# A change to a kernel

A Trainium2 kernel in raw Bass. Each change is traced through the code before it is run; then its result is given, and at the end why.

## The inputs

From the reference program:

~~~python
kernel_name = 'mk_recurrent_d2_jaxref_r8_9a9610'
~~~

The reference program's inputs, by name, type and shape:

~~~text
L0_attn_x: float32 [8, 512, 128]
L0_attn_W_dq: float32 [64, 128]
L0_attn_W_uq: float32 [128, 64]
L0_attn_W_dkv: float32 [64, 128]
L0_attn_W_uk: float32 [128, 64]
L0_attn_W_uv: float32 [128, 64]
L0_attn_W_o: float32 [128, 128]
L0_ffn_w1: float32 [8, 128, 64]
L0_ffn_b1: float32 [8, 64]
L0_ffn_w2: float32 [8, 64, 128]
L0_ffn_b2: float32 [8, 128]
L0_ffn_centroids: float32 [8, 128]
L0_ffn_w_route: float32 [8, 128]
L1_attn_Wk: float32 [64, 128]
L1_attn_bk: float32 [64]
L1_attn_Wv: float32 [128, 128]
L1_attn_bv: float32 [128]
L1_attn_Wq: float32 [64, 128]
L1_attn_bq: float32 [64]
L1_attn_gamma: float32 [128]
L1_attn_beta: float32 [128]
L1_ffn_weight: float32 [128, 128]
~~~

## The kernel

This version passes the check below. Parts that the changes do not touch are left out, as marked.

~~~python
from contextlib import ExitStack
import concourse.bass as bass
from concourse import mybir
ALU = mybir.AluOpType
ACT = mybir.ActivationFunctionType
F32 = mybir.dt.float32
BF16 = mybir.dt.bfloat16
AX_X = mybir.AxisListType.X
P = 128
HEADS, HD = 16, 8
EXPERTS, HID = 8, 64
DS = 64
VK = 128 + DS
LR = 0.01
LN_EPS = 1e-5
NORM_EPS = 1e-12
NEG = -1e30
PARTS = 3
QUAD = 32
STACK_DMAS, WRITE_DMAS = 4, 6
# ... lines 21 to 26 stand in the diff
UNITS = 10
ONES = 1 + 0x3F80 / 2 ** 23
LEVELS = 7
SQ = 32
IN_SQUARE = 4
A_PIECES = ("xnt", "q", "k", "logits", "gt", "m_rows0", "h0", "h1", "h2", "h3", "v", "gb0", "gb1", "gb2", "gb3", "m_rows1", "out")
C0_PIECES = ("c_xn2t", "c_kt", "c_vk", "c_gram", "lev_a1", "lev_a2", "lev_a3", "lev_a4", "lev_a5", "lev_a6",
             "lev_d1", "lev_d2", "lev_d3", "lev_d4", "lev_d5", "c_u0", "c_u1", "c_u2", "c_u3", "c_r1", "c_r2", "c_r3", "c_y0", "c_y1", "c_y2")
# ... lines 35 to 71 left out
PLAN_SECOND = ("load_x", "ln1_stats", "ln1_rstd", "ln1_norm", "xnt", "q", "k", "stacks0", "stacks1")
PLAN_NEXT = ("rn", "logits", "gates", "gate_norm", "gt", "h0", "h1", "h2", "h3", "gelu", "v", "m_parts0", "m_rows0", "m_parts1")
PLAN_OLDER = ("c_u3", "c_y3", "c_out")
PLAN_CURRENT = ("gb0", "gb1", "gb2", "gb3", "out", "pv0", "pv1", "pv2", "yt", "x1", "m_rows1", "zero_state")
SEQUENCES = 8
class SecondLayer:
    TILES3, TILES2 = 10, 5
    def __init__(self, tiles3, tiles2, vk, squares, small, banks):
# ... lines 80 to 83 left out
        self.diag, self.inv_sq, self.invT_sq, self.a_sq = (squares4[:, n, :].rearrange("p (i c) -> p i c", c=SQ) for n in range(4))
# ... lines 85 to 91 left out
class Seq:
    def __init__(self, c):
        self.c, self.parity = c, c % 2
    def count(self, per, k):
        return self.c * per + k
def head_of(grp, hh):
    return FH * (grp // FILLS) + FILLS * hh + grp % FILLS
def iteration(second, nxt, cur, prev, older, plan=PLAN):
    for step in range(1 + max(at[0] for at in plan)):
        for u in range(UNITS):
            if step < GROUPS:
                yield "unit", (cur, nxt, step, u)
            for name in plan.get((step, u), []):
# ... lines 105 to 110 left out
                of = second if name in PLAN_SECOND else nxt if name in PLAN_NEXT else \
                    cur if name in PLAN_CURRENT or name.startswith("last:") else older if name in PLAN_OLDER else prev
                name = name.removeprefix("last:").removeprefix("prev:")
                if of is not None:
                    yield name, (of, step) if name in ("pv0", "pv1") else (of, step - 1) if name in ("pv2", "yt") else (of,)
# ... lines 116 to 125 left out
def numbers(pieces, last_apart=False):
    table, count = {}, [0, 0]
    for piece, at in schedule():
        if piece in pieces:
            own = int(last_apart and at[0].c == SEQUENCES - 1)
            table[at[0].c, piece] = count[own]
            count[own] += 1
# ... lines 133 to 135 left out
def after(eng, sem, value):
    if value > 0:
        eng.wait_ge(sem, value)
def two_layers(nc, x_in, W_dq, W_uq, W_dkv, W_uk, W_uv, W_o, w1_in, b1_in, w2_in, b2_in, cent_in, route_in,
               Wk_in, bk_in, Wv_in, bv_in, Wq_in, bq_in, gamma_in, beta_in, sign_in, out):
    SEQS, TOK, D = x_in.shape
    NT = TOK // P
# ... lines 143 to 146 left out
    with ExitStack() as ctx:
        def sb(name, shape, dt=F32):
            return ctx.enter_context(nc.sbuf_tensor(name, shape, dt))
# ... lines 150 to 153 left out
        ps_s = psum("ps_s", [P, 2, 512])
        ps_e = psum("ps_e", [P, 2, 512])
# ... lines 156 to 160 left out
        identb = sb("identb", [P, P], BF16)
        negmask = sb("negmask", [P, P], BF16)
        eye_sq = sb("eye_sq", [P, SQ])
        low_sq = sb("low_sq", [P, SQ])
        up_sq = sb("up_sq", [P, IN_SQUARE, SQ])
        strict = sb("strict", [P, P])
        pick = sb("pick", [MAXROW, NC, P], BF16)
# ... lines 168 to 173 stand in the diff
        uqT = sb("uqT", [QL, P])
        oT = sb("oT", [P, P])
        wqeT = sb("wqeT", [P, P])
        keffT = sb("keffT", [KVL, P])
        veff = sb("veff", [KVL, P])
        w_q = sb("w_q", [P, P])
        w_k = sb("w_k", [P, P])
# ... lines 181 to 192 left out
        b2p = sb("b2p", [MAXROW, PARTS, P], BF16)
# ... lines 194 to 204 left out
        qst = [sb(f"qst{p}", [P, HEADS, TOK], BF16) for p in range(2)]
        kst = [sb(f"kst{p}", [P, HEADS, TOK], BF16) for p in range(2)]
        vaug = sb("vaug", [P, NT, HEADS, 32])
# ... lines 208 to 212 left out
        xnT = [sb(f"xnT{p}", [P, TOK]) for p in range(2)]
# ... lines 214 to 216 left out
        parts = [sb(n, [P, PARTS, TOK], BF16) for n in ("qparts", "kparts")]
        rest = [xn[:, :, :].rearrange("p i d -> p (i d)"), sb("krest", [P, TOK])[:, :]]
# ... lines 219 to 229 left out
        gparts = sb("gparts", [P, NT, PARTS, QUAD], BF16)
        gT = sb("gT", [MAXROW, TOK], BF16)
        hid = sb("hid", [P, NC, TOK])
        tG = sb("tG", [P, TOK])
        cand = sb("cand", [P, NT, HEADS, 3])
        nm = sb("nm", [P, NT, HALF_HEADS])
        nmrest = sb("nmrest", [P, NT, HALF_HEADS])
        mparts = sb("mparts", [P, NT, PARTS, 32], BF16)
        mrow = sb("mrow", [PARTS * 32, TOK], BF16)
        prob = sb("prob", [P, UNITS, 512])
        yT = sb("yT", [P, TOK])
# ... lines 241 to 245 left out
        body = SecondLayer([tile3(sb(f"second{n}", [P, TOK])[:, :]) for n in range(SecondLayer.TILES3)],
                           [sb(f"second_flat{n}", [P, TOK])[:, :] for n in range(SecondLayer.TILES2)],
                           sb("vk", [P, NT, VK])[:, :, :], [sb(n, [P, P])[:, :] for n in ("rhs", "u_sb", "state")], small,
                           (ps_c0[:, :], ps_c1[:, :]))
        done = [t[:, 2 * n:2 * n + 2, :].bitcast(F32) for t in (qst[0], kst[0]) for n in range(HEADS // 2)]
        small = [[None, sb(f"last_{n}", shape)] for n, shape in (
            ("stats", [P, NT, 6]), ("mv", [P, NT, 2]), ("vare", [P, 2, NT]), ("rstd", [P, 2, NT]))]
        last = SecondLayer([t.rearrange("p a (x d) -> p (a x) d", d=P) for t in done[:SecondLayer.TILES3]],
                           [t.rearrange("p a c -> p (a c)") for t in done[SecondLayer.TILES3:SecondLayer.TILES3 + SecondLayer.TILES2]],
                           parts[0][:, :, :].rearrange("p r q -> p (r q)").bitcast(F32).rearrange("p (i d) -> p i d", i=NT),
                           [rest[1][:, P * n:P * n + P] for n in range(3)], small, (ps_s[:, 0, :], ps_s[:, 1, :]))
# ... lines 257 to 263 stand in the diff
        s_filled s_emptied e_filled e_emptied
        stats0 stats1 mv0 mv1 var0 var1 rstd0 rstd1 norm0 norm1 norm2
        ss_ready ssm_ready rn_ready hi_ready mid_ready parts_ready
        cos_ready top_ready keep_ready dlt_ready ex_ready gm_ready gsum_ready grec_ready gate_ready
        ghi_ready grest_ready gmid_ready gparts_ready gelu_ready tg_ready
        nm_ready mhi_ready mrest_ready mmid_ready mparts_ready
        rden_ready attg_ready x1_ready y3_filled early_ready sy_ready
        diag_ready dtmp_ready inv1_ready invt_ready pair_ready blocks_ready turned_ready tf_ready syg_ready out_ready""".split()
        S = {n: sem(n) for n in names}
        second_names = """c0_filled c0_emptied c1_filled c1_emptied stats1 mv1 var1 rstd1 norm1 norm2
        diag_ready dtmp_ready inv1_ready invt_ready pair_ready blocks_ready turned_ready tf_ready syg_ready out_ready stored""".split()
        body.S = S
        last.S = {n: sem("last_" + n) for n in second_names}
# ... lines 277 to 281 left out
        def half(t, lv, a):
            return t[:, :, :].rearrange("p i (n a w) -> p i n a w", a=2, w=1 << lv)[:, :, :, a, :]
        def half_bank(bank, lv, a):
            return bank[:, :].rearrange("p (i n a w) -> p i n a w", i=NT, a=2, w=1 << lv)[:, :, :, a, :]
        def bcast(ap, axis, n):
            ap = ap.unsqueeze(axis)
            shape = list(ap.shape)
            shape[axis] = n
            return ap.to_broadcast(shape)
        def run(pieces):
            for name, at in schedule():
                if name in pieces:
                    pieces[name](*at)
# ... lines 295 to 306 left out
        zero_loads = [(b2f[QUAD * r + EXPERTS * n:QUAD * r + EXPERTS * (n + 1), :], b2_in) for r in range(PARTS) for n in range(PARTS)] + [
# ... lines 308 to 313 left out
        def _(sp):
            sp.dma_start(xn[:, :, :], x_view[0]).then_inc(S["x_loaded"], 16)
            for dst, src in q_loads:
                sp.dma_start(dst, src).then_inc(S["q_loaded"], 16)
            for dst, src in k_loads:
                sp.dma_start(dst, src).then_inc(S["k_loaded"], 16)
            sp.dma_start(att[:, :, :], x_view[1]).then_inc(S["second_loaded"], 16)
            sp.wait_ge(S["small_zeroed"], 1)
            for dst, src in zero_loads + loads:
                sp.dma_start(dst, src).then_inc(S["loaded"], 16)
            def dram(view, b):
                return view[b.c]
            def load_residual(b):
                after(sp, S["x1_ready"], b.count(1, 0))
                sp.dma_start(x_res[:, :, :], dram(x_view, b)).then_inc(S["res_loaded"], 16)
            def load_x(b):
# ... lines 330 to 336 stand in the diff
                    sp.dma_start(to.rearrange("d h q -> h d q"), parts[n][:, r, :]).then_inc(S["scratch_written"], 16)
            def load_stacks(b, half):
                heads = slice(HALF_HEADS * half, HALF_HEADS * (half + 1))
                span = slice(HALF_HEADS * TOK * half, HALF_HEADS * TOK * (half + 1))
                loaded = S[f"stack_loaded{half}_{b.parity}"]
                after(sp, S["e_filled"], b.count(GROUPS * UNITS, GROUPS * UNITS * (half - 3) // 2))
                sp.wait_ge(S["scratch_written"], 16 * b.count(WRITE_DMAS, WRITE_DMAS))
# ... lines 344 to 353 stand in the diff
                sp.dma_start(max_scratch, mrow[:, :]).then_inc(S["mscratch_written"], 16)
                sp.wait_ge(S["mscratch_written"], b.count(32, 16 * half + 16))
# ... lines 356 to 361 stand in the diff
                sp.wait_ge(S["ones_ready"], 1)
                for p in range(2):
                    sp.dma_start(kst[p][PAIRS:SROWS, :, :], bcast(ones_bf[:, :], 1, HEADS)).then_inc(S["ones_loaded"], 16)
            def c_out(b):
                r, o = second_layer(b)
                if b.c == SEQS - 1:
                    return store_last(b, slice(NT - 1, NT), 2)
                sp.wait_ge(r.S["out_ready"], o.count(1, 1))
                sp.dma_start(dram(out_view, b), r.out_sb[:, :, :]).then_inc(r.S["stored"], 16)
            def store_last(b, tiles, n):
                sp.wait_ge(last.S["out_ready"], n)
                sp.dma_start(dram(out_view, b)[:, tiles, :], last.out_sb[:, tiles, :]).then_inc(last.S["stored"], 16)
            run({"gb0": load_residual, "load_x": load_x, "q": lambda b: write_parts(b, 0), "k": lambda b: write_parts(b, 1),
                     "stacks0": lambda b: load_stacks(b, 0), "stacks1": lambda b: load_stacks(b, 1),
                     "m_rows0": lambda b: m_rows(b, 0), "m_rows1": lambda b: m_rows(b, 1), "late_loads": load_late, "c_out": c_out,
                     "early_out": lambda b: store_last(b, slice(0, NT - 1), 1)})
            sp.wait_ge(body.S["stored"], 16 * (SEQS - 1))
            sp.wait_ge(last.S["stored"], 32)
        @block.gpsimd
        def _(pool):
            g = nc.gpsimd
            steps = [0]
            def chain(ins):
                steps[0] += 1
                ins.then_inc(S["mask_step"], 1)
                pool.wait_ge(S["mask_step"], steps[0])
# ... lines 388 to 390 left out
            g.memset(halfpow[:, :, :], -0.5).then_inc(S["small_zeroed"], 1)
# ... lines 392 to 394 left out
            chain(g.tensor_copy(identb[:, :], ident[:, :]))
            g.memset(body.state, 0.0).then_inc(S["const_ready"], 1)
            chain(g.memset(ones_row[:, :], 1.0))
            g.memset(ones_bf[:, :], 1.0).then_inc(S["ones_ready"], 1)
            def constants():
                chain(g.memset(negmask[:, :], 0.0))
                chain(g.affine_select(out=negmask[:, :], in_=negmask[:, :], compare_op=ALU.is_ge, fill=NEG, base=0,
                                      pattern=[[-1, P]], channel_multiplier=1))
                for n, t in enumerate((wkT[:, 0:DS], wqT[:, 0:DS])):
                    g.memset(t, 0.0).then_inc(S["const_ready"], 1)
                    pool.wait_ge(S["const_ready"], n + 2)
# ... lines 406 to 408 left out
                g.memset(gT[:, :], 0.0).then_inc(S["const_ready"], 1)
# ... lines 410 to 413 left out
            def masks():
                chain(g.memset(vaug[:, :, :, :], 0.0))
                for odd in range(FILLS):
                    chain(g.memset(vaug[:, :, odd:HEADS:FILLS, FW * odd + HD:FW * odd + HD + 1], 1.0))
                chain(g.memset(pick[:, :, :], 0.0))
                for r in range(PARTS):
                    chain(g.affine_select(out=pick[:, :, :].rearrange("p c (a f) -> p c a f", a=2),
                                          in_=pick[:, :, :].rearrange("p c (a f) -> p c a f", a=2),
                                          compare_op=ALU.not_equal, fill=1.0, base=-EXPERTS * r,
# ... lines 423 to 428 stand in the diff
                full = body.hn
                low = full[:, 0, :].rearrange("p (n a) -> p n a", a=2)[:, :, 0]
                chain(g.memset(full[:, :, :], 0.0))
                chain(g.memset(low, 1.0))
                chain(g.affine_select(out=low, in_=low, compare_op=ALU.is_equal, fill=0.0, base=-1,
                                      pattern=[[-2, P // 2]], channel_multiplier=1))
                for n in range(P // SQ):
                    sq = slice(SQ * n, SQ * n + SQ)
# ... lines 437 to 448 left out
                for n in range(P // SQ):
                    sq = slice(SQ * n, SQ * n + SQ)
# ... lines 451 to 473 left out
            def token_norms(b):
# ... lines 475 to 477 left out
                after(pool, S["norm1"], NT * (b.c - 1))
                after(pool, S["cos_ready"], b.count(1, 0))
                g.tensor_tensor(rn[:, :], ssm[:, :], halfpow[:, 0, :], ALU.pow).then_inc(S["rn_ready"], 1)
            def gates(b):
                pool.wait_ge(S["gate_ready"], b.count(1, 1))
                def rows(n):
                    return gparts[:, :, :, EXPERTS * n:EXPERTS * (n + 1)]
                g.tensor_copy(rows(0), bcast(gate[:, :, :], 2, PARTS)).then_inc(S["ghi_ready"], 1)
# ... lines 486 to 488 left out
                g.tensor_copy(rows(1), bcast(grest[:, :, :], 2, PARTS)).then_inc(S["gmid_ready"], 1)
                pool.wait_ge(S["gmid_ready"], b.count(1, 1))
                g.tensor_tensor(rows(2), bcast(grest[:, :, :], 2, PARTS), rows(1), ALU.subtract).then_inc(S["gparts_ready"], 1)
            def m_parts(b, half):
                H = HALF_HEADS
                pool.wait_ge(S["nm_ready"], b.count(2, half + 1))
                if half:
# ... lines 496 to 499 left out
                pool.wait_ge(S["mhi_ready"], b.count(2, half + 1))
                g.tensor_tensor(nmrest[:, :, :], nm[:, :, :], mparts[:, :, 0, 0:H], ALU.subtract).then_inc(S["mrest_ready"], 1)
                pool.wait_ge(S["mrest_ready"], b.count(2, half + 1))
                g.tensor_copy(mparts[:, :, 1, 0:H], nmrest[:, :, :]).then_inc(S["mmid_ready"], 1)
                pool.wait_ge(S["mmid_ready"], b.count(2, half + 1))
                g.tensor_tensor(mparts[:, :, 2, 0:H], nmrest[:, :, :], mparts[:, :, 1, 0:H], ALU.subtract).then_inc(S["mparts_ready"], 1)
            def x1_piece(b):
                p = b.parity
# ... lines 508 to 515 left out
            def c_gram(b):
                r, o = second_layer(b)
                pool.wait_ge(r.S["diag_ready"], o.count(P // SQ, P // SQ))
                g.tensor_tensor(r.a_sq, r.diag, bcast(low_sq[:, :], 1, NT), ALU.mult).then_inc(r.S["dtmp_ready"], 1)
                pool.wait_ge(r.S["dtmp_ready"], o.count(1, 1))
                g.tensor_tensor(r.inv_sq, bcast(eye_sq[:, :], 1, NT), r.a_sq, ALU.subtract).then_inc(r.S["inv1_ready"], 1)
                g.tensor_tensor(r.pair_up[:, 0, :, :], r.diag, bcast(up_sq[:, 0, :], 1, NT), ALU.mult).then_inc(r.S["pair_ready"], 1)
# ... lines 523 to 525 left out
            def c_out(b):
# ... lines 527 to 536 left out
                g.tensor_tensor(r.out_sb[:, :, :], x1[b.parity][:, :, :], r.syg[:, :, :], ALU.add).then_inc(r.S["out_ready"], 1)
            def c_ffn(b):
# ... lines 539 to 545 left out
                g.tensor_tensor(last.out_sb[:, :, :], x1[b.parity][:, :, :], last.syg[:, :, :], ALU.add).then_inc(S["early_ready"], 1)
# ... lines 547 to 557 left out
        def _(pe):
            mm, tr = nc.tensor.matmul, nc.tensor.transpose
            pe.wait_ge(S["const_ready"], 1)
            done = [0]
            def prep(ins):
                done[0] += 1
                ins.then_inc(S["prep_pe"], 1)
            def ready(n):
                pe.wait_ge(S["prep_out"], n)
            def before_maxima():
                pe.wait_ge(S["const_ready"], 4)
                keep_busy(4)
            def keep_busy(n):
                for _ in range(n):
                    mm(ps_e[:, 1, :].rearrange("p (a c) -> p a c", c=P), identb[:, :], bcast(identb[:, :], 1, 4), start=True, stop=True,
                       skip_group_check=True)
# ... lines 574 to 589 left out
            def prepare():
                pe.wait_ge(S["loaded"], LOADED)
# ... lines 592 to 612 left out
            def settle():
                pe.wait_ge(S["masks_ready"], 2)
                pe.wait_ge(S["ones_loaded"], 32)
                ready(PREP_OUT)
            def a_fill(b, n):
                after(pe, S["a_emptied"], A_NUMBER[b.c, n])
            def c0_fill(b, n):
                r, o = second_layer(b)
                after(pe, r.S["c0_emptied"], C0_NUMBER[b.c, n])
            def c1_fill(b, n):
                r, o = second_layer(b)
                after(pe, r.S["c1_emptied"], C1_NUMBER[b.c, n])
            def tok(i):
                return slice(i * P, (i + 1) * P)
            def xnt(b):
                a_fill(b, "xnt")
                pe.wait_ge(S["norm0"], b.count(NT, NT))
                for i in range(NT):
                    last = tr(ps_a[:, tok(i)], x_tile(b)[:, i, :], ident[:, :])
# ... lines 632 to 634 left out
            def qk(b, n):
                bank = ps_a
                if b.c == 0 and n == 1:
                    bank = ps_v
# ... lines 639 to 641 left out
                mm(bank[:, :], (w_q, w_k)[n][:, :], xnT[b.parity][:, :], start=True, stop=True).then_inc(S["a_filled"], 1)
                if b.c + n in (1, 2) and b.c < 2:
                    keep_busy(4)
            def v(b):
# ... lines 646 to 648 left out
                for i in range(NT):
                    last = mm(ps_a[:, tok(i)], xnT[b.parity][:, tok(i)], w_v[:, :], start=True, stop=True)
                last.then_inc(S["a_filled"], 1)
            def logits(b):
                a_fill(b, "logits")
                for i in range(NT):
                    last = mm(ps_a[:, 16 * i:16 * i + 16], xnT[b.parity][:, tok(i)], rwT[:, :], start=True, stop=True)
                last.then_inc(S["a_filled"], 1)
            def gt(b):
                a_fill(b, "gt")
                pe.wait_ge(S["gparts_ready"], b.count(1, 1))
                for i in range(NT):
                    last = tr(ps_a[:, :].bitcast(BF16)[0:MAXROW, tok(i)],
                              gparts[:, i, :, :].rearrange("p r e -> p (r e)"), identb[:, :])
                last.then_inc(S["a_filled"], 1)
            def h(b, c):
                a_fill(b, f"h{c}")
                mm(ps_a[:, :], w1s[:, 2 * c:2 * c + 2, :].rearrange("p e f -> p (e f)"), xnT[b.parity][:, :], start=True, stop=True)\
# ... lines 667 to 669 left out
            def gb(b, c):
                a_fill(b, f"gb{c}")
                mm(ps_a[:, :], pick[:, c, :], gT[:, :], start=True, stop=True).then_inc(S["a_filled"], 1)
            def out_piece(b):
                a_fill(b, "out")
                pe.wait_ge(S["b2_ready"], PARTS)
                for i in range(NT):
                    for c in range(NC):
                        mm(ps_a[:, tok(i)], hid[:, c, tok(i)], w2s[:, c, :], start=(i == 0 and c == 0), stop=False,
                           skip_group_check=True)
                    last = mm(ps_a[:, tok(i)], gT[:, tok(i)], b2s[:, :], start=False, stop=True, skip_group_check=True)
                last.then_inc(S["a_filled"], 1)
            def m_rows(b, half):
                a_fill(b, f"m_rows{half}")
                pe.wait_ge(S["mparts_ready"], b.count(2, half + 1))
                for i in range(NT):
                    last = tr(ps_a[:, :].bitcast(BF16)[0:PARTS * 32, tok(i)],
                              mparts[:, i, :, :].rearrange("p r h -> p (r h)"), identb[:, :])
                last.then_inc(S["a_filled"], 1)
            def unit(cur, nxt, grp, u):
                if nxt is not None:
                    s_unit(nxt, grp, u)
                if cur is not None:
                    e_unit(cur, grp, u)
                else:
                    keep_busy(1)
            def e_unit(b, grp, u):
                q, k = qst[b.parity], kst[b.parity]
                bank = u % 2
                after(pe, S["e_emptied"], b.count(GROUPS * UNITS, UNITS * grp + u - 1))
                if grp % 2 == 0 and u == 0:
# ... lines 701 to 731 stand in the diff
                if piece == 0:
                    after(pe, S["v_emptied"], b.count(2 * FILLS, 2 * (grp // FILLS)))
                    if grp == 0:
                        pe.wait_ge(S["v_ready"], b.count(1, 1))
                        pe.wait_ge(S["a_emptied"], A_NUMBER[b.c, "v"] + 1)
                pe.wait_ge(S["e_emptied"], b.count(GROUPS * UNITS, UNITS * grp + (4, 8, 10)[piece]))
                for j, u0, at in (((0, 0, 0),), ((1, 4, 0), (3, 4, 384)), ((2, 8, 0),))[piece]:
                    for hh in range(GH):
                        u, o = (u0 + hh, at) if j != 2 else (u0 + hh // 2, 256 * (hh % 2))
                        last = mm(ps_v[32 * hh:32 * hh + 32, P * j:TOK], vaug[:, j, head_of(grp, hh), :],
                                  prob[:, u, o:o + TOK - P * j], start=(j == 0 and grp % FILLS == 0),
                                  stop=(j == 2 and grp % FILLS == FILLS - 1), skip_group_check=True)
                last.then_inc(S["pv_used"], 1)
            def yt(b, grp):
                if grp % FILLS < FILLS - 1:
                    return
                pe.wait_ge(S["v_emptied"], b.count(2 * FILLS, 2 * (grp // FILLS) + 1))
                for i in range(NT):
                    last = tr(ps_v[:, tok(i)], yT[:, tok(i)], ident[:, :])
                last.then_inc(S["yt_filled"], 1)
            def c_xn2t(b):
# ... lines 753 to 755 left out
                for i in range(NT):
                    last = tr(r.ps_c0[:, tok(i)], r.xn2[:, i, :], ident[:, :])
                last.then_inc(r.S["c0_filled"], 1)
            def c_ht(b):
# ... lines 760 to 762 left out
                for i in range(NT):
                    last = tr(r.ps_c1[:, tok(i)], r.hn[:, i, :], ident[:, :])
                last.then_inc(r.S["c1_filled"], 1)
            def c_kt(b):
# ... lines 767 to 769 left out
                mm(r.ps_c0[:, :], wkT[:, :], r.hT[:, :], start=True, stop=True).then_inc(r.S["c0_filled"], 1)
            def c_qt(b):
                r, o = second_layer(b)
                c1_fill(b, "c_qt")
                mm(r.ps_c1[:, :], wqT[:, :], r.hT[:, :], start=True, stop=True).then_inc(r.S["c1_filled"], 1)
            def c_vk(b):
                r, o = second_layer(b)
                for bank, fill, filled, n in ((r.ps_c0, c0_fill, "c0_filled", "c_vk"), (r.ps_c1, c1_fill, "c1_filled", "c_vk")):
                    fill(b, n)
                    for m in range(2):
                        i = m if bank is r.ps_c0 else 2 + m
                        last = mm(bank[:, VK * m:VK * (m + 1)], r.hT[:, tok(i)], wvk[:, :], start=True, stop=True)
                    last.then_inc(r.S[filled], 1)
            def c_gram(b):
                r, o = second_layer(b)
                c0_fill(b, "c_gram")
                for i in range(NT):
                    last = mm(r.ps_c0[:, tok(i)], r.kT[:, tok(i)], r.kT[:, tok(i)], start=True, stop=True)
                last.then_inc(r.S["c0_filled"], 1)
                c1_fill(b, "c_gram")
                for i in range(NT):
                    last = mm(r.ps_c1[:, tok(i)], r.kT[:, tok(i)], r.qT[:, tok(i)], start=True, stop=True)
                last.then_inc(r.S["c1_filled"], 1)
            def squares(bank, lhsT, rhs, at):
                for i in range(NT):
                    for row, col in at:
                        last = mm(bank[SQ * col:SQ * col + SQ, SQ * i:SQ * i + SQ], lhsT(row, col, i), rhs[SQ * row:SQ * row + SQ, i, :],
                                  start=True, stop=True, skip_group_check=True)
# ... lines 798 to 801 left out
            H = 2 * SQ
            def lev_a(b, lv):
# ... lines 804 to 813 left out
                else:
                    pe.wait_ge(r.S["blocks_ready"], blocks_moved(b))
                    pe.wait_ge(r.S["turned_ready"], o.count(P // SQ, P // SQ))
                    for i in range(NT):
                        last = mm(r.ps_c0[H:P, H * i:H * i + H], r.gram[0:H, i, H:P], r.inv_lo[0:H, i, :], start=True, stop=True,
                                  skip_group_check=True)
# ... lines 820 to 823 left out
            def lev_d(b, lv):
# ... lines 825 to 837 left out
                else:
                    for i in range(NT):
                        last = mm(r.ps_c1[0:H, H * i:H * i + H], r.a_hi[H:P, i, :], r.invT[H:P, i, H:P], start=True, stop=True,
                                  skip_group_check=True)
# ... lines 842 to 854 left out
            def c_r(b, c):
                r, o = second_layer(b)
                c0_fill(b, f"c_r{c}")
                mm(r.ps_c0[:, 0:P], r.kT[:, tok(c)], r.state[:, :], start=True, stop=True).then_inc(r.S["c0_filled"], 1)
# ... lines 859 to 868 left out
            def c_y(b, c):
# ... lines 870 to 873 left out
                if c < NT - 1:
                    mm(r.ps_c0[:, 0:P], r.vk[:, c, VK - P:VK], r.u_sb[:, :], start=True, stop=True).then_inc(r.S["c0_filled"], 1)
# ... lines 876 to 897 left out
        def _(act):
# ... lines 899 to 903 left out
            def prep(n, dst, src, scale=None):
                act.wait_ge(S["prep_pe"], n)
                (copy(dst, src) if scale is None else nc.scalar.mul(dst, src, scale)).then_inc(S["prep_out"], 1)
# ... lines 907 to 916 left out
            def prepare():
                act.wait_ge(S["loaded"], LOADED)
                act.wait_ge(S["route_loaded"], 16)
                act.wait_ge(S["cent_rn_ready"], 1)
                nc.scalar.mul(rw[0:EXPERTS, :], nat["cent"][:, :], cent_rn[:, 1:2]).then_inc(S["prep_out"], 1)
                prep(6, vecT[:, :], ps_c0[:, 0:NC + 4])
                act.wait_ge(S["prep_out"], 7)
                nc.scalar.mul(bq_lr[:, :], vecT[:, NC + 3:NC + 4], LR).then_inc(S["prep_out"], 1)
                prep(7, rwT[:, :], ps_c1[:, 0:2 * EXPERTS])
            def prepare2():
                act.wait_ge(S["const_ready"], 4)
# ... lines 928 to 931 left out
                af(sgT[:, :], ps_c1[:, P:2 * P], ACT.Sign).then_inc(S["prep_sign"], 1)
                act.wait_ge(S["prep_sign"], 1)
                nc.scalar.mul(sgT[:, :], sgT[:, :], 0.5).then_inc(S["prep_out"], 1)
# ... lines 935 to 948 left out
            def xnt(b):
                a_full(b, "xnt")
                copy(xnT[b.parity][:, :], ps_a[:, :]).then_inc(S["a_emptied"], 1)
# ... lines 952 to 965 left out
            def v(b):
# ... lines 967 to 971 left out
                copy(vaug[:, :, 0:HEADS:FILLS, 0:HD], by_turn[:, :, :, 0, :]).then_inc(S["v_ready"], 1)
                copy(vaug[:, :, 1:HEADS:FILLS, FW:FW + HD], by_turn[:, :, :, 1, :]).then_inc(S["a_emptied"], 1)
# ... lines 974 to 976 left out
            def gt(b):
                a_full(b, "gt")
                copy(gT[:, :], ps_a[:, :].bitcast(BF16)[0:MAXROW, 0:TOK]).then_inc(S["a_emptied"], 1)
# ... lines 980 to 989 left out
            def m_rows(b, half):
                a_full(b, f"m_rows{half}")
                after(act, S["mscratch_written"], b.count(32, 16 * half))
                copy(mrow[:, :], ps_a[:, :].bitcast(BF16)[0:PARTS * 32, 0:TOK]).then_inc(S["a_emptied"], 1)
            def unit(cur, nxt, grp, u):
                if cur is None:
                    return
                act.wait_ge(S["e_filled"], cur.count(GROUPS * UNITS, UNITS * grp + u + 1))
                if u in (0, 4, 8):
                    after(act, S["pv_used"], cur.count(3 * GROUPS, 3 * (grp - 1) + u // 4 + 1))
                af(prob[:, u, :], ps_e[:, u % 2, :], ACT.Exp).then_inc(S["e_emptied"], 1)
            def pv(b, grp):
                if grp != FILLS - 1:
                    return
                act.wait_ge(S["pv_used"], b.count(3 * GROUPS, 3 * grp + 3))
# ... lines 1005 to 1021 left out
            def c_gram(b):
                r, o = second_layer(b)
                c0_full(b, "c_gram")
                for n in range(P // SQ):
                    sq = slice(SQ * n, SQ * n + SQ)
                    nc.scalar.mul(r.diag[sq, :, :], r.ps_c0[sq, :].rearrange("p (i d) -> p i d", i=NT)[:, :, sq], LR).then_inc(r.S["diag_ready"], 1)
# ... lines 1028 to 1063 left out
        def _(dve):
            vec = nc.vector
            def prepare():
                dve.wait_ge(S["loaded"], LOADED)
                vec.tensor_scalar(w2s[:, :, :], w2s[:, :, :], 0.5, None, ALU.mult).then_inc(S["prep_out2"], 1)
                vec.tensor_scalar(b2r[:, 0, :], b2f[:, :], 0.5, None, ALU.mult).then_inc(S["prep_out2"], 1)
                dve.wait_ge(S["prep_out2"], 2)
                vec.tensor_copy(b2p[:, 0, :], b2r[:, 0, :]).then_inc(S["prep_out2"], 1)
                dve.wait_ge(S["prep_out2"], 3)
                vec.tensor_tensor(b2r[:, 1, :], b2r[:, 0, :], b2p[:, 0, :], ALU.subtract).then_inc(S["prep_out2"], 1)
                dve.wait_ge(S["prep_out2"], 4)
                vec.tensor_copy(b2p[:, 1, :], b2r[:, 1, :]).then_inc(S["prep_out2"], 1)
                dve.wait_ge(S["prep_out2"], 5)
                vec.tensor_tensor(b2p[:, 2, :], b2r[:, 1, :], b2p[:, 1, :], ALU.subtract).then_inc(S["prep_out2"], 1)
                dve.wait_ge(S["prep_out2"], 6)
                for r in range(PARTS):
                    vec.tensor_copy(b2s[QUAD * r:QUAD * (r + 1), :], b2p[QUAD * r:QUAD * (r + 1), r, :]).then_inc(S["b2_ready"], 1)
            def before_maxima():
                dve.wait_ge(S["const_ready"], 4)
            def settle():
                dve.wait_ge(S["masks_ready"], 2)
                dve.wait_ge(S["prep_out"], PREP_OUT)
# ... lines 1086 to 1118 left out
            def split_rest(b, n):
                dve.wait_ge(S["hi_ready"], b.count(2, n + 1))
                after(dve, S["parts_ready"], b.count(2, 0))
                bank = ps_v if b.c == 0 and n == 1 else ps_a
                vec.tensor_tensor(rest[n], bank[:, :], parts[n][:, 0, :], ALU.subtract).then_inc(S["a_emptied"], 1)
# ... lines 1124 to 1128 left out
            def logits(b):
# ... lines 1130 to 1132 left out
                vec.tensor_tensor(coss[:, :, :], lg[:, :, 0:EXPERTS], bcast(rn[:, :], 2, EXPERTS), ALU.mult).then_inc(S["cos_ready"], 1)
# ... lines 1134 to 1144 left out
            def gate_norm(b):
# ... lines 1146 to 1153 left out
                vec.tensor_tensor(gate[:, :, :], gm[:, :, :], bcast(grec[:, :], 2, EXPERTS), ALU.mult).then_inc(S["gate_ready"], 1)
# ... lines 1155 to 1163 left out
            def unit(cur, nxt, mgrp, u):
                if nxt is None:
                    return
                i, keys, hds = S_UNIT[u]
# ... lines 1168 to 1174 left out
            def m_parts(b, half):
                dve.wait_ge(S["s_emptied"], b.count(GROUPS * UNITS, GROUPS * UNITS * (half + 1) // 2))
# ... lines 1177 to 1179 left out
            def pv(b, grp):
                if grp == GROUPS - 1:
                    dve.wait_ge(S["pv_used"], b.count(3 * GROUPS, 3 * grp + 3))
                    vec.tensor_copy(yT[:, :], ps_v[:, :]).then_inc(S["v_emptied"], 1)
            def yt(b, grp):
# ... lines 1185 to 1195 left out
                vec.tensor_tensor(att[:, :, w * fill:w * (fill + 1)].rearrange("p i (h d) -> p i h d", h=FH), y[:, :, :, 0:HD],
                                  bcast(rden[:, :, :], 3, HD), ALU.mult).then_inc(S["v_emptied"], 1)
# ... lines 1198 to 1216 left out
            def lev_d(b, lv):
                r, o = second_layer(b)
                H = P // 2
                def bank(t, rows, width):
                    return t[rows, 0:NT * width].rearrange("p (i c) -> p i c", c=width)
                if lv <= IN_SQUARE:
                    c0_full(b, f"lev_d{lv}")
                    vec.tensor_tensor(r.inv_sq, r.inv_sq, bank(r.ps_c0, slice(0, P), SQ), ALU.subtract).then_inc(r.S["c0_emptied"], 1)
                    dve.wait_ge(r.S["c0_emptied"], C0_NUMBER[b.c, f"lev_d{lv}"] + 1)
                    squares_turned(r)
                elif lv == IN_SQUARE + 1:
                    c0_full(b, f"lev_d{lv}")
                    rows = slice(SQ, 2 * SQ)
                    vec.tensor_scalar(r.inv_lo[rows, :, 0:SQ], bank(r.ps_c0, rows, SQ), -1.0, None, ALU.mult).then_inc(r.S["c0_emptied"], 1)
                    c1_full(b, f"lev_d{lv}")
                    rows = slice(0, SQ)
                    vec.tensor_scalar(r.invT[rows, :, SQ:2 * SQ], bank(r.ps_c1, rows, SQ), -1.0, None, ALU.mult).then_inc(r.S["invt_ready"], 1)
                    rows = slice(H, H + SQ)
                    vec.tensor_scalar(r.invT[rows, :, H + SQ:P], bank(r.ps_c1, rows, SQ), -1.0, None, ALU.mult).then_inc(r.S["c1_emptied"], 1)
                else:
                    c1_full(b, f"lev_d{lv}")
                    vec.tensor_scalar(r.invT[0:H, :, H:P], bank(r.ps_c1, slice(0, H), H), -1.0, None, ALU.mult).then_inc(r.S["c1_emptied"], 1)
# ... lines 1239 to 1254 left out
            def x1_piece(b):
# ... lines 1256 to 1262 left out
                vec.tensor_tensor(x1[b.parity][:, :, :], x_res[:, :, :], att[:, :, :], ALU.add).then_inc(S["x1_ready"], 1)
# ... lines 1264 to 1303 left out
S_UNIT = [(i, (P * i, P * i + P), (0, 1, 2, 3)) for i in range(4)] + [
# ... lines 1305 to 1328 left out
~~~

## The check

Each version is built for the chip and then run in the instruction-level simulator with its race detector on. The run must end, and the outputs must be finite and agree with the reference within bounds. A version can fail by a data race, a semaphore race, a deadlock, NaN or inf, wrong values, a read of memory that it has not written, or a refusal by the build. The simulator fills memory that was never written with NaN and refuses most reads of bytes that still belong to an earlier tile.

## Change 1, to the kernel above

~~~diff
--- before.py
+++ after.py
@@ -21,6 +21,9 @@
 PAIRS = PARTS * PARTS * HD
 MAXROW = 96
 SROWS = PAIRS + PARTS
+MROWS = 128 - SROWS
+EVEN = 48
+FIRST_WIDE = 2
 HALF_HEADS = 8
 GROUPS, GH = 4, 4
 FILLS, FH, FW = 2, 8, 16
@@ -168,6 +171,7 @@
         halfpow = sb("halfpow", [P, 2, 4])
         ones_row = sb("ones_row", [1, P])
         ones_bf = sb("ones_bf", [PARTS, TOK], BF16)
+        zeros_bf = sb("zeros_bf", [PARTS, TOK], BF16)
         nat = {n: sb("nat_" + n, s) for n, s in (
             ("dq", [QL, P]), ("uq", [P, QL]), ("dkv", [KVL, P]), ("uk", [P, KVL]), ("uv", [P, KVL]), ("o", [P, P]),
             ("wk", [DS, P]), ("wv", [P, P]), ("wq", [DS, P]), ("sg", [P, P]), ("cent", [EXPERTS, P]))}
@@ -257,7 +261,7 @@
         max_scratch = nc.dram_tensor("max_scratch", (PARTS * 32, TOK), BF16).ap()
         q_scratch = nc.dram_tensor("q_scratch", (2, HD, PARTS, HEADS, TOK), BF16).ap()
         k_scratch = nc.dram_tensor("k_scratch", (2, PARTS, HD, HEADS, TOK), BF16).ap()
-        names = """const_ready mask_step loaded ones_ready ones_loaded prep_pe prep_out prep_out2 prep_sign small_zeroed b2_ready
+        names = """pads_loaded0 pads_loaded1 zeros_ready const_ready mask_step loaded ones_ready ones_loaded prep_pe prep_out prep_out2 prep_sign small_zeroed b2_ready
         q_loaded k_loaded cent_loaded route_loaded second_loaded late_loaded cent_ss_ready cent_rn_ready masks_ready
         x_loaded res_loaded scratch_written stack_loaded0_0 stack_loaded1_0 stack_loaded0_1 stack_loaded1_1 mscratch_written mrow_loaded stored
         a_filled a_emptied c0_filled c0_emptied c1_filled c1_emptied pv_used yt_filled v_emptied v_ready
@@ -330,7 +334,7 @@
                 sp.wait_ge(S["parts_ready"], b.count(2, -1))
                 sp.dma_start(xn[:, :, :], dram(x_view, b)).then_inc(S["x_loaded"], 16)
             def write_parts(b, n):
-                after(sp, S[f"stack_loaded1_{b.parity}"], 16 * STACK_DMAS * (b.c // 2))
+                after(sp, S[f"stack_loaded1_{b.parity}"], 16 * (STACK_DMAS * (b.c // 2) + max(b.c // FIRST_WIDE - 1, 0)))
                 for r, ready in enumerate(("hi_ready", "mid_ready", "parts_ready")):
                     sp.wait_ge(S[ready], b.count(2, n + 1))
                     to = (q_scratch[b.parity][:, r], k_scratch[b.parity][r])[n]
@@ -344,10 +348,19 @@
                 q_rows = q_scratch[b.parity].rearrange("d r h q -> (d r) (h q)")[:, span]
                 k_rows = k_scratch[b.parity].rearrange("s d h q -> (s d) (h q)")[:, span]
                 n3 = PARTS * HD
+                if b.c >= FIRST_WIDE:
+                    sp.wait_ge(S["zeros_ready"], 1)
+                    sp.dma_start(qst[b.parity][PAIRS:SROWS, heads, :], bcast(zeros_bf[:, :], 1, HALF_HEADS)).then_inc(loaded, 16)
                 for s in range(PARTS):
                     sp.dma_start(qst[b.parity][n3 * s:n3 * s + n3, heads, :].rearrange("p h q -> p (h q)"), q_rows,
                                  max_dma_last_dim=4096).then_inc(loaded, 16)
                 sp.dma_start(kst[b.parity][0:PAIRS, heads, :].rearrange("p h q -> p (h q)"), bcast(k_rows, 1, PARTS)).then_inc(loaded, 16)
+            def load_pads(p):
+                few = MROWS - EVEN
+                for st, of in ((qst[p], identb), (kst[p], negmask)):
+                    for rows in (slice(few, MROWS), slice(0, few)):
+                        sp.dma_start(st[SROWS + rows.start:SROWS + rows.stop, :, :].rearrange("p h (i c) -> p (h i) c", c=P),
+                                     bcast(of[rows, :], 1, HEADS * NT)).then_inc(S[f"pads_loaded{p}"], 16)
             def m_rows(b, half):
                 sp.wait_ge(S["a_emptied"], A_NUMBER[b.c, f"m_rows{half}"] + 1)
                 after(sp, S["mrow_loaded"], b.count(32, 16 * half))
@@ -356,6 +369,8 @@
                 sp.dma_start(qst[b.parity][PAIRS:SROWS, HALF_HEADS * half:HALF_HEADS * (half + 1), :].rearrange("r h q -> r (h q)"),
                              max_scratch.rearrange("(r h) q -> r h q", r=PARTS)[:, 0:HALF_HEADS, :].rearrange("r h q -> r (h q)"),
                              max_dma_last_dim=4096).then_inc(S["mrow_loaded"], 16)
+                if half and b.c < 2:
+                    load_pads(b.parity)
             def load_late():
                 for dst, src in late_loads:
                     sp.dma_start(dst, src).then_inc(S["late_loaded"], 16)
@@ -423,6 +438,7 @@
                                           pattern=[[-2, NC], [-1, 2], [0, HID]], channel_multiplier=1))
                 pool.sem_inc(S["masks_ready"], 1)
             def masks2():
+                g.memset(zeros_bf[:, :], 0.0).then_inc(S["zeros_ready"], 1)
                 chain(g.memset(strict[:, :], 1.0))
                 chain(g.affine_select(out=strict[:, :], in_=strict[:, :], compare_op=ALU.is_gt, fill=0.0, base=0,
                                       pattern=[[1, P]], channel_multiplier=-1))
@@ -701,31 +717,42 @@
                     pe.wait_ge(S["mrow_loaded"], b.count(32, 8 * grp + 16))
                 todo = [(u, 0, 0)] if u < 4 else [(u - 4, 1, 0), (u - 4, 3, 384)] if u < 8 else \
                     [(2 * (u - 8), 2, 0), (2 * (u - 8) + 1, 2, 256)]
+                masked = MROWS if b.c >= FIRST_WIDE else 0
                 if u < 4:
-                    diag = ps_e[:, bank, 0:P].rearrange("p (a c) -> p a c", a=1)
+                    diag = ps_e[:, bank, masked:P].rearrange("p (a c) -> p a c", a=1)
                 else:
                     step = 384 if u < 8 else 256
-                    diag = ps_e[:, bank, :].rearrange("p (a c) -> p a c", c=P)[:, 0:step // P + 1:step // P, :]
-                mm(diag, negmask[:, :], bcast(identb[:, :], 1, len(todo)), start=True, stop=False, skip_group_check=True)
+                    diag = ps_e[:, bank, :].rearrange("p (a c) -> p a c", c=P)[:, 0:step // P + 1:step // P, masked:P]
+                mm(diag, negmask[:, :], bcast(identb[:, masked:P], 1, len(todo)), start=True, stop=False, skip_group_check=True)
                 for hh, j, at in todo:
                     hd = head_of(grp, hh)
-                    last = mm(ps_e[:, bank, at:at + TOK - P * j], k[0:SROWS, hd, tok(j)], q[0:SROWS, hd, P * j:TOK],
-                              start=False, stop=True, skip_group_check=True)
+                    if masked:
+                        last = mm(ps_e[:, bank, at:at + P], k[:, hd, tok(j)], q[:, hd, tok(j)],
+                                  start=False, stop=True, skip_group_check=True)
+                    own = P if masked else 0
+                    if P * j + own < TOK:
+                        last = mm(ps_e[:, bank, at + own:at + TOK - P * j], k[0:SROWS, hd, tok(j)], q[0:SROWS, hd, P * j + own:TOK],
+                                  start=False, stop=True, skip_group_check=True)
                 last.then_inc(S["e_filled"], 1)
             def s_unit(b, grp, u):
                 q, k = qst[b.parity], kst[b.parity]
                 bank = u % 2
                 after(pe, S["s_emptied"], b.count(GROUPS * UNITS, UNITS * grp + u - 1))
                 if grp % 2 == 0 and u == 0:
-                    pe.wait_ge(S[f"stack_loaded{grp // 2}_{b.parity}"], 16 * STACK_DMAS * (b.c // 2 + 1))
+                    pe.wait_ge(S[f"stack_loaded{grp // 2}_{b.parity}"], 16 * (STACK_DMAS * (b.c // 2 + 1) + b.c // FIRST_WIDE))
                 i, keys, hds = S_UNIT[u]
+                wide = b.c >= FIRST_WIDE
+                if b.c in (FIRST_WIDE, FIRST_WIDE + 1) and grp == 0 and u == 0:
+                    pe.wait_ge(S[f"pads_loaded{b.parity}"], 64)
+                rows, masked = (P, MROWS) if wide and u < NT else (PAIRS, 0)
                 for n, hh in enumerate(hds):
                     w = keys[1] - keys[0]
                     hd = head_of(grp, hh)
-                    last = mm(ps_s[:, bank, w * n:w * (n + 1)], q[0:PAIRS, hd, tok(i)], k[0:PAIRS, hd, keys[0]:keys[1]],
+                    last = mm(ps_s[:, bank, w * n:w * (n + 1)], q[0:rows, hd, tok(i)], k[0:rows, hd, keys[0]:keys[1]],
                               start=(n == 0), stop=True, skip_group_check=True)
                 if u < NT:
-                    last = mm(ps_s[:, bank, :].rearrange("p (a c) -> p a c", a=GH), identb[:, :], bcast(negmask[:, :], 1, GH),
+                    last = mm(ps_s[:, bank, :].rearrange("p (a c) -> p a c", a=GH)[:, :, masked:P], identb[:, :],
+                              bcast(negmask[:, masked:P], 1, GH),
                               start=False, stop=True, skip_group_check=True)
                 last.then_inc(S["s_filled"], 1)
             def pv(b, grp, piece):
~~~

### Trace

1. The hunks in order.
 - Constants: MROWS = 128 - 75 = 53, EVEN = 48, FIRST_WIDE = 2.
 - `zeros_bf` [3, 512] BF16: 1 KiB per partition.
 - Semaphores `pads_loaded0`, `pads_loaded1`, `zeros_ready`.
 - `write_parts`: new threshold on `stack_loaded1_*`.
 - `load_stacks`: one more DMA for b.c >= 2, zeros into `qst` rows 72:75. `load_pads` is new: rows 75:128 of `qst` and `kst`.
 - `m_rows`: calls `load_pads` for half 1 of sequences 0 and 1.
 - `masks2`: memset of `zeros_bf`.
 - `e_unit` and `s_unit`: a 128-row diagonal matmul from sequence 2 on, narrower mask matmuls in `ps_e` and `ps_s`, new wait values.

2. Space and names. Growth is 1 KiB, and the total cannot be formed because many allocations are left out. The new names stand in the string that `S = {n: sem(n) for n in names}` splits, so `S["zeros_ready"]` and `S[f"pads_loaded{p}"]` exist.

3. Stack counts. Does each threshold equal what was issued? Per half and parity, sequences 0 and 1 issue 3 + 1 = 4 DMAs; later ones issue 5.
 - `s_unit` waits `16 * (STACK_DMAS * (b.c // 2 + 1) + b.c // FIRST_WIDE)`: c=0 gives 4 DMAs, c=2 gives 8+1=9, c=4 gives 12+2=14, c=6 gives 16+3=19. Issued: 4, 9, 14, 19. Odd sequences give the same figures.
 - `write_parts` waits for what came before: c=2 gives 4+0, c=4 gives 8+1=9, c=6 gives 12+2=14. These match the totals through c-2.
 - Can a later load fill an earlier wait? `load_stacks(c)` first waits on `e_filled` of c-2, which PE raises after its own stack wait for c-2. The shared-semaphore hazard that the Trainium skill describes under why a DMA increments by 16 does not arise, since the full total of everything issued is awaited.

4. Zero DMA. The destination is `qst[parity][72:75, heads, :]`, shape [3, 8, 512]; the source is [3, 512] broadcast to the same shape. Does it overwrite maxima still in use? The preceding wait is `e_filled` >= 40c + 40*(half-3)//2. For c=2, half 0 gives 20 and half 1 gives 40. Twenty units are groups 0 and 1 of sequence 0, whose heads by `head_of` are 0,2,4,6 and 1,3,5,7: exactly half 0. Forty is all of sequence 0. The increment sits on a unit's last matmul, and the Trainium skill's TensorE page states that matmuls complete in program order. Earlier maxima writes were awaited by PE through `mrow_loaded` before those units. Ordered.

5. Zero DMA against the same sequence's maxima. `m_rows(b, half)` writes the same rows later. Its chain is PE's wait on `stack_loaded` (now including the zeros), `s_emptied` >= 20*(half+1) in DVE `m_parts`, Pool `mparts_ready`, PE transpose, ACT, `a_emptied`, SP. All wide score reads of that half precede it, and so does the zero write. This also covers the newly widened read of rows 72:75 by `s_unit`.

6. Source of zeros. `g.memset(zeros_bf[:, :], 0.0).then_inc(S["zeros_ready"], 1)` precedes the SP wait of 1. The next Pool instruction, a memset of `strict`, touches other bytes. Could SP block Pool? PE's `settle` waits for `masks_ready` 2; whether that second increment comes from `masks2` is in omitted lines. What the printed part shows is that `masks2` begins with this memset without any wait, and the SP wait appears only for sequence 2. No cycle is visible.

7. Pad geometry. few = 53 - 48 = 5, so the slices are rows 5:53 to partitions 80:128 and rows 0:5 to partitions 75:80. Together they fill 75:128. The destination views are [48, 64, 128] and [5, 64, 128], with 16 heads times 4 tiles = 64; the sources broadcast on axis 1 to 64. Every head and token is written. Descriptor load: 48*64 rows over 16 engines is 192 each, and 5*64 over 5 is 64, far under 65,535. Four DMAs add 64, the value PE awaits.

8. Are `identb` and `negmask` written and ordered before SP reads them? Both are built by Pool through `chain`, which waits on each step. SP reaches `load_pads` after `a_emptied` of `m_rows1`, which descends from Pool's `mparts_ready` in sequence 0. PE's `before_maxima` also awaits `const_ready` 4, which Pool raises after the `negmask` chain. Ordered.

9. Pad writes against concurrent reads. During sequences 0 and 1 the matmuls read `k[0:SROWS]`, `q[0:SROWS]` or `[0:PAIRS]`; pads begin at 75. Disjoint. First wide use is `s_unit(2, 0, 0)`, with `pads_loaded0` >= 64; sequence 3 waits `pads_loaded1`. The later `e_unit` of either sequence follows on the same PE queue. Pads for sequence 0 are issued right behind the DMA that brings `mrow_loaded` to 32, with no wait of SP between them; `s_unit(2)` comes in the next iteration. Sequence 1's pads likewise precede sequence 3. No deadlock.

10. Do pads survive? `load_stacks` writes 0:72 and 72:75, `m_rows` 72:75. `last` reuses `qst[0]` and `kst[0]` on all partitions for sequence 7, whose own attention uses parity 1. Its first writes are in omitted lines; those tiles also hold rows 0:75, which sequence 6 already read in `e_unit`, and the wide read precedes or carries the same `e_filled` increment.

11. Score values. `negmask[p, j]` keeps 0 for p >= j, else -1e30. In `s_unit` the pads add sum over r<53 of ident[r,m]*negmask[r,n]: negmask[m,n] for m<53, zero otherwise. Rows 72:75 add 0*1, the ones being awaited in `settle`. Columns n<53 of rows m>=53 need 0, because n<m. Columns 53:128 get the mask matmul; rows m<53 there receive -2e30, still finite and masked. Every block is right.

12. Exponent values. In `e_unit` the output is [key, query]. Pads give negmask[query,key] for query<53; the diagonal matmul covers queries 53:128 through `identb[:, masked:P]`. No overlap and no gap. Maxima rows are inside `k[:, ...]`, `q[:, ...]`, so they count once.

13. PSUM bits. In `e_unit`, `start=True` on columns 53:128 clears the bank's bits. The wide matmul overwrites columns 0:53 and adds on 53:128; the remaining columns are overwritten by the second matmul. Ranges: u<4 covers 0:128 and 128:512. u 4..7 covers 0:128, 128:384, then j=3 at 384:512, where 384+128 < 512 is false and the tail is skipped. u 8..9 covers 0:128, 128:256, 256:384, 384:512. All 512 columns are written. In `s_unit`, the start on n=0 clears, four heads fill 512 columns, then columns 53:128 of each add.

14. Legality. Mask shapes match: [P,1,75], [P,2,75] and [P,4,75]. `identb[:, 53:]` starts at 106 bytes, a multiple of the 2-byte element, which the Trainium skill's SBUF page requires; the PSUM offset of 212 bytes is a multiple of 4. The 128-row operands start at partition 0.

15. Weighing. Counts, first writes, ordering and mask algebra all close. The riskiest new access is the wide score read of `qst` rows 72:75, closed by the stack wait on one side and `s_emptied` before `m_rows` on the other. Residual doubt lies in the omitted `last` setup and in total space. The forecast is a pass.

Verdict before the run: it passes the check (chance of passing: 87 in 100).

### Result

The version passed the check. It also gave the right result on a Trainium2 chip.

## Why change 1 passed

A near version failed with a semaphore race:

~~~text
SemaphoreRace: PE (I-1942) waits for semaphore $103 zeros_loaded >= 16, which can be met by SP (I-168) (incremented it to 16) and also by SP (I-176) (incremented it to 32): on hardware the wait may pass after either.
~~~

From that version to this one:

~~~diff
--- before.py
+++ after.py
@@ -262,5 +262,5 @@
         q_scratch = nc.dram_tensor("q_scratch", (2, HD, PARTS, HEADS, TOK), BF16).ap()
         k_scratch = nc.dram_tensor("k_scratch", (2, PARTS, HD, HEADS, TOK), BF16).ap()
-        names = """pads_loaded0 pads_loaded1 zeros_ready zeros_loaded const_ready mask_step loaded ones_ready ones_loaded prep_pe prep_out prep_out2 prep_sign small_zeroed b2_ready
+        names = """pads_loaded0 pads_loaded1 zeros_ready const_ready mask_step loaded ones_ready ones_loaded prep_pe prep_out prep_out2 prep_sign small_zeroed b2_ready
         q_loaded k_loaded cent_loaded route_loaded second_loaded late_loaded cent_ss_ready cent_rn_ready masks_ready
         x_loaded res_loaded scratch_written stack_loaded0_0 stack_loaded1_0 stack_loaded0_1 stack_loaded1_1 mscratch_written mrow_loaded stored
@@ -335,5 +335,5 @@
                 sp.dma_start(xn[:, :, :], dram(x_view, b)).then_inc(S["x_loaded"], 16)
             def write_parts(b, n):
-                after(sp, S[f"stack_loaded1_{b.parity}"], 16 * STACK_DMAS * (b.c // 2))
+                after(sp, S[f"stack_loaded1_{b.parity}"], 16 * (STACK_DMAS * (b.c // 2) + max(b.c // FIRST_WIDE - 1, 0)))
                 for r, ready in enumerate(("hi_ready", "mid_ready", "parts_ready")):
                     sp.wait_ge(S[ready], b.count(2, n + 1))
@@ -351,5 +351,5 @@
                 if b.c >= FIRST_WIDE:
                     sp.wait_ge(S["zeros_ready"], 1)
-                    sp.dma_start(qst[b.parity][PAIRS:SROWS, heads, :], bcast(zeros_bf[:, :], 1, HALF_HEADS)).then_inc(S["zeros_loaded"], 16)
+                    sp.dma_start(qst[b.parity][PAIRS:SROWS, heads, :], bcast(zeros_bf[:, :], 1, HALF_HEADS)).then_inc(loaded, 16)
                 for s in range(PARTS):
                     sp.dma_start(qst[b.parity][n3 * s:n3 * s + n3, heads, :].rearrange("p h q -> p (h q)"), q_rows,
@@ -740,9 +740,7 @@
                 after(pe, S["s_emptied"], b.count(GROUPS * UNITS, UNITS * grp + u - 1))
                 if grp % 2 == 0 and u == 0:
-                    pe.wait_ge(S[f"stack_loaded{grp // 2}_{b.parity}"], 16 * STACK_DMAS * (b.c // 2 + 1))
+                    pe.wait_ge(S[f"stack_loaded{grp // 2}_{b.parity}"], 16 * (STACK_DMAS * (b.c // 2 + 1) + b.c // FIRST_WIDE))
                 i, keys, hds = S_UNIT[u]
                 wide = b.c >= FIRST_WIDE
-                if wide and grp % 2 == 0 and u == 0:
-                    pe.wait_ge(S["zeros_loaded"], 16 * (2 * (b.c - FIRST_WIDE) + grp // 2 + 1))
                 if b.c in (FIRST_WIDE, FIRST_WIDE + 1) and grp == 0 and u == 0:
                     pe.wait_ge(S[f"pads_loaded{b.parity}"], 64)
~~~

The easiest place to break was the completion count for the new zero DMA into `qst[b.parity][PAIRS:SROWS, heads, :]`. The near version counted every such DMA, both halves and all sequences, on one semaphore, `zeros_loaded`. Its PE wait for 16 could be met by SP I-168, which raised it to 16, and also by SP I-176, which raised it to 32; these are likely the zero DMAs of half 0 and half 1 of sequence 2, since nothing between them made SP wait for PE to pass the first wait or for the first of these DMAs to complete.

The passing version increments `loaded`, that is `S[f"stack_loaded{half}_{b.parity}"]`, one semaphore per half and parity. PE waits for the full total, `16 * (STACK_DMAS * (b.c // 2 + 1) + b.c // FIRST_WIDE)`: 9 DMAs at sequence 2, 14 at 4, 19 at 6. No later DMA can fill that wait, because the next load on the same semaphore first awaits `e_filled` of the sequence two earlier, which PE raises only after its own wait. `write_parts` was recounted too: 4, 9, 14.

The rule is in the message; the Trainium skill's DMA page gives the hardware reason: two DMAs in flight on one semaphore can mix their partial increments.

The trace in hindsight. The forecast was right. Step 3 decided it: totals 4, 9, 14, 19 recount correctly, and it names the `e_filled` gate against a later load filling an earlier wait. Step 7's "64 over 5 is 64" and "192 each" hold, before the completion descriptor. Step 11's "-2e30" holds for rows m < 53 in columns 53:128, since both the pads and the mask matmul add there; for m >= 53 the pads add zero. One clause is inexact: step 6 says the SP wait "appears only for sequence 2", but `if b.c >= FIRST_WIDE` repeats it in every sequence from 2 on; its conclusion stands, since `zeros_ready` needs to reach 1 only once. Steps 2, 6 and 10 rested partly on left-out lines: the space total, the place of the second `masks_ready` increment, and the first writes of `last`. The passing run shows no fault from any of the three in the simulator, and the correct chip result agrees.

To carry over. When a DMA is added to a load that is repeated per half and per buffer, check that each later increment of its semaphore is ordered after the wait or after the increments that the wait counts, and recount every wait on that semaphore, including those of other engines and of later rounds.
